# A change to a kernel

A Trainium2 kernel in raw Bass for eight cores. Each change is traced through the code before it is run; then its result is given, and at the end why.

## The inputs

From the reference program:

~~~python
kernel_name = 'mk_seq_preln_d1_jaxref_2048_329c16'
~~~

The reference program's inputs, by name, type and shape, before any split over the cores:

~~~text
L0_attn_hidden_states: float32 [4, 2048, 2048]
L0_attn_in_proj_w: float32 [5152, 2048]
L0_attn_conv_w: float32 [3072, 4]
L0_attn_conv_b: float32 [3072]
L0_attn_dt_bias: float32 [32]
L0_attn_A_log: float32 [32]
L0_attn_D: float32 [32]
L0_attn_ssm_norm_w: float32 [2048]
L0_attn_out_proj_w: float32 [2048, 2048]
L0_attn_input_ln_w: float32 [2048]
L0_attn_post_ln_w: float32 [2048]
L0_attn_gate_w: float32 [8192, 2048]
L0_attn_up_w: float32 [8192, 2048]
L0_attn_down_w: float32 [2048, 8192]
L0_ffn_w_gate: float32 [8192, 2048]
L0_ffn_w_up: float32 [8192, 2048]
L0_ffn_w_down: float32 [2048, 8192]
~~~

## The kernel

This version passes the check below. Parts that the changes do not touch are left out, as marked.

~~~python
import numpy as np
import concourse.bass as bass
import concourse.mybir as mybir
from concourse.bass_utils import run_bass_kernel_spmd
from concourse.alu_op_type import AluOpType as OP
F32 = mybir.dt.float32
BF16 = mybir.dt.bfloat16
I32 = mybir.dt.int32
I16 = mybir.dt.int16
AF = mybir.ActivationFunctionType
AX = mybir.AxisListType
D = 2048
T = 1024
# ... lines 14 to 31 left out
ROT = [[] for _ in range(112)]
# ... lines 33 to 37 left out
INPUTS = (
    ("xT", [D, TN]), ("xprevT", [D, TN]), ("winT", [41, 128, 2048]),
    ("woutT", [16, 128, 2048]), ("wgT", [64, 128, 2048]),
    ("wuT", [64, 128, 2048]), ("wdT", [16, 128, 8192]),
# ... lines 42 to 63 left out
PLACES = (
# ... lines 65 to 79 left out
    ("xt7", 164, 128, 2048, F32), ("xt8", 172, 128, 2048, F32),
    ("sq0", 124, 128, 512, F32), ("sq1", 126, 128, 512, F32),
    ("rscr", 128, 32, T, F32), ("rdtv", 132, 32, T, F32),
    ("rL", 136, 32, T, F32), ("rwl", 140, 32, T, F32),
    ("wxp", 144, 128, 2048, BF16), ("xb", 148, 128, 8 * T, BF16),
    ("wr0", 164, 128, 2048, BF16), ("wr1", 168, 128, 2048, BF16),
    ("wr2", 172, 128, 2048, BF16), ("wr3", 176, 128, 2048, BF16),
    ("rg0", 180, 128, 1028, BF16), ("rg1", 182.0625, 128, 1028, BF16),
    ("rg2", 184.125, 128, 1028, BF16), ("expL", 186.25, 96, T, F32),
    ("H", 190.25, 128, 1024, F32), ("lnt0", 194.25, 128, 512, F32),
    ("lnt1", 196.25, 128, 512, F32), ("ddiag", 198.25, 128, 2048, BF16),
    ("zeros32", 202.25, 32, Q, F32), ("xtp1", 124, 128, 1024, BF16),
    ("cs", 32, 128, 16 * T, BF16), ("P", 64, 128, 128, F32),
    ("bsw", 68, 128, 4 * T, BF16), ("lfl", 76, 24, 32 * Q, BF16),
    ("cc", 84, 128, 16 * T, BF16), ("ya", 116, 128, 16 * T, BF16),
    ("L3", 116, 32, 3 * T, BF16), ("wl2", 144, 32, 2 * T, BF16),
    ("pexp", 126, 64, 128, F32), ("selblk", 76, 96, 2048, F32),
    ("xtb1", 180, 128, 1024, BF16), ("wl3", 182, 96, T, BF16),
    ("onesel", 184, 24, 1024, BF16),
    ("e0", 186.25, 128, 512, BF16), ("e1", 187.25, 128, 512, BF16),
    ("gt0", 188.25, 128, 512, BF16), ("gt1", 189.25, 128, 512, BF16),
    ("Hb0", 194.25, 128, 1024, BF16), ("Hb1", 196.25, 128, 1024, BF16),
    ("wxt0", 0, 128, 2048, BF16), ("wxt1", 4, 128, 2048, BF16),
    ("tmpH", 8, 128, 512, F32), ("sqr0", 10, 128, 512, F32), ("sqr1", 12, 128, 512, F32),
    ("wo4", 148, 128, 2048, BF16), ("wo5", 152, 128, 2048, BF16),
    ("wo6", 156, 128, 2048, BF16), ("wo7", 160, 128, 2048, BF16),
# ... lines 106 to 112 stand in the diff
    ("wd1", 37, 128, 2048, BF16), ("wd2", 41, 128, 2048, BF16),
    ("wd3", 45, 128, 2048, BF16), ("g4", 113, 128, 16 * T, BF16),
    ("wg0", 181, 128, 2048, BF16), ("wu0", 185, 128, 2048, BF16),
    ("wg1", 189, 128, 2048, BF16), ("wu1", 177, 128, 2048, BF16),
# ... lines 117 to 122 stand in the diff
    ("p5t0", 191, 128, 512, F32), ("p5t1", 193, 128, 512, F32),
    ("xqt0", 44, 128, 512, F32), ("xqt1", 46, 128, 512, F32),
    ("run0", 195, 128, 512, F32), ("run1", 197, 128, 512, F32),
    ("dg1", 199, 128, 512, F32), ("scbc0", 201, 128, 512, F32),
    ("part0", 36, 128, 512, F32), ("part1", 38, 128, 512, F32),
    ("scbc1", 40, 128, 512, F32), ("cols", 48, 128, 128, F32),
    ("tqg0", 32, 128, 2048, BF16), ("tqu0", 36, 128, 2048, BF16),
    ("tqg1", 40, 128, 2048, BF16), ("tqu1", 44, 128, 2048, BF16),
    ("wt0", 177, 128, 1024, F32), ("wt1", 181, 128, 1024, F32),
    ("wt2", 185, 128, 1024, F32), ("wt3", 189, 128, 1024, F32),
    ("utmp", 193, 128, 512, F32),
    ("stg0", 195, 128, T, BF16), ("stg1", 197, 128, T, BF16),
    ("gsbc0", 201, 128, 512, F32), ("gsbc1", 199, 128, 512, F32),
    ("z8", 49, 128, 64 * T, BF16),
    ("td", 0, 128, 16 * 1024, BF16),
    ("maxc", 32, 128, 128, F32),
    ("qt0", 36, 128, 512, I16), ("qt1", 37, 128, 512, I16),
    ("dg2", 38, 128, 512, F32),
    ("zbc0", 40, 128, 512, F32), ("zbc1", 42, 128, 512, F32),
    ("ebc0", 44, 128, 512, F32), ("ebc1", 46, 128, 512, F32),
    ("fdw0", 177, 128, 1024, F32), ("fdw1", 181, 128, 1024, F32),
    ("fdw2", 185, 128, 1024, F32), ("fdw3", 189, 128, 1024, F32),
        ("h2t0", 197, 128, 512, F32), ("h2t1", 199, 128, 512, F32),
    ("tmp7", 201, 128, 512, F32),
)
GROUPS = ([("dt" if k < 0 else "xb", k, 0, n) for n in range(2) for k in range(-1, 8)]
# ... lines 149 to 152 left out
FIRST = {}
# ... lines 154 to 158 left out
OUT = [x for m in range(22) for x in ((m, 0), (m - 6, 1)) if 0 <= x[0] < 16]
# ... lines 160 to 167 left out
class Prog:
    def __init__(self):
# ... lines 170 to 175 left out
        self.pb = [nc.alloc_psum_tensor(f"pb{i}", [128, 512], F32) for i in range(8)]
# ... lines 177 to 179 left out
        for n, _, s in CAST_CONSTS:
# ... lines 181 to 184 left out
        b["hal"] = nc.alloc_sbuf_tensor("c_hal", [128, 48], BF16)
        b["tail"] = nc.alloc_sbuf_tensor("c_tail", [128, 24], BF16)
        b["le"] = nc.alloc_sbuf_tensor("c_le", [32, 8], F32)
        b["abc3"] = nc.alloc_sbuf_tensor("c_abc3", [128, 16], F32)
        b["onesm"] = nc.alloc_sbuf_tensor("c_onesm", [128, 128], F32)
        base = (nc.sbuf_base + 63) // 64 * 64
        for n, kb, p, c, dt in PLACES:
            b[n] = nc.alloc_sbuf_tensor_at(n, [p, c], dt, offset=base + int(kb * KB))
        self.b = {n: t[:] for n, t in b.items()}
        self.sems = {}
    def s(self, name):
        if name not in self.sems:
            self.sems[name] = self.nc.alloc_semaphore(name)
        return self.sems[name]
    def bar(self, e, c):
        e.drain().then_inc(self.s("stage"), 1)
        e.wait_ge(self.s("stage"), 5 * c.up("stage"))
    def sync_program(self, e):
        b, h, s, c = self.b, self.h, self.s, Count()
        for n, _, _ in CONSTS:
            e.dma_start(out=b[n], in_=h[n]).then_inc(s("const_ld"), 16)
        e.wait_ge(s("const_ld"), 16 * len(CONSTS))
        self.bar(e, c)
        self.sync_mixer(e)
        e.wait_ge(s("rs_norm4"), 32)
        for m in range(16):
            if m >= 2:
                e.wait_ge(s("p4_add"), m - 1)
            e.dma_start(out=b[f"p3x{m % 2}"], in_=h["xT"][m * 128:(m + 1) * 128, 3:TN]).then_inc(s(f"p4_ld{m % 2}"), 16)
            for j in range(4 * m, 4 * m + 4):
                self.sync_mean(e, j)
        for j in range(64, 384):
            self.sync_mean(e, j)
        for m in range(16):
            e.wait_ge(s("dn_ev"), 96 + 2 * (m + 1))
            e.dma_start(out=h["sch2"][m * 128:(m + 1) * 128, :], in_=b["r2a"][:, m * T:(m + 1) * T]).then_inc(s("h2_st"), 16)
        e.wait_ge(s("gu_mm"), 128)
        for i in range(256):
            m, q = divmod(i, 4)
            if i == 3:
                e.wait_ge(s("p5_nrm"), 32)
            if i >= 4:
                e.wait_ge(s("q_w"), i - 3)
            e.dma_start(out=b[f"wt{i % 4}"], in_=h["fgT" if q < 2 else "fuT"][m, :, (q % 2) * 1024:(q % 2 + 1) * 1024]).then_inc(s(f"tw_ld{i % 4}"), 16)
        io = self.down_io()
        for i in range(8 * len(VISITS)):
            m, q = VISITS[i // 8][0], i % 8
            if i < 4:
                e.wait_ge(s("q_w"), 253 + i)
            else:
                e.wait_ge(s("q_td"), i - 3)
            e.dma_start(out=b[f"fdw{i % 4}"], in_=h["fdT"][m, :, q * 1024:(q + 1) * 1024]).then_inc(s(f"tw_ld{i % 4}"), 16)
            if i == 4:
                e.wait_ge(s("z_st1"), 16 * 64)
                e.wait_ge(s("ev_g"), 128)
                self.sync_h2(e, 0)
# ... lines 241 to 261 left out
    def sync_h2(self, e, g):
        m, n0 = self.group(g)
        e.dma_start(out=self.b[f"h2t{g % 2}"], in_=self.h["sch2"][m * 128:(m + 1) * 128, n0:n0 + 512]).then_inc(self.s(f"h2_ld{g % 2}"), 16)
    def sync_down(self, e, x):
        s = self.s
        _, kind, g = x
# ... lines 268 to 270 left out
        else:
            m, n0 = self.group(g)
            e.wait_ge(s("d_out"), g + 1)
            e.dma_start(out=self.h["outT"][m * 128:(m + 1) * 128, n0:n0 + 512], in_=self.b[f"h2t{g % 2}"]).then_inc(s(f"out_st{g % 2}"), 16)
# ... lines 275 to 283 left out
    def sync_mixer(self, e):
        b, h, s = self.b, self.h, self.s
        for q in range(16):
# ... lines 287 to 289 left out
            elif q == 13:
                e.wait_ge(s("x_nrm"), 32)
            elif q == 15:
# ... lines 293 to 306 left out
            for k in range(3):
                e.dma_start(out=b["lfl"][3 * i + k:3 * i + k + 1, :].rearrange("p (h q) -> p h q", h=32),
                            in_=b["L3"][0:32, k * T + i * Q:k * T + i * Q + Q]).then_inc(s("lfl_ld"), 16)
        e.wait_ge(s("cv_out"), len(UNITS))
        for par in range(2):
            e.dma_start(out=b["bsw"][64 * par:64 * par + 64, :],
                        in_=b["xb"][64 - 64 * par:128 - 64 * par, 4 * T:8 * T]).then_inc(s("bsw_ld"), 16)
        e.wait_ge(s("wl_sp"), 3)
        for k in range(2):
            e.dma_start(out=b["wl3"][32 + 32 * k:64 + 32 * k, :], in_=b["wl2"][0:32, k * T:(k + 1) * T]).then_inc(s("wl3_ld"), 16)
        e.wait_ge(s("sc_y"), 64)
        for i, (m, n) in enumerate(OUT):
            if i >= 3:
                e.wait_ge(s("op_ev"), i - 2)
            e.dma_start(out=b[f"lnl{i % 3}"], in_=h["scln"][m * 128:(m + 1) * 128, 512 * n:512 * n + 512]).then_inc(s(f"lnl_ld{i % 3}"), 16)
    def sync_ln_store(self, e, i):
        n, m = divmod(i, 16)
        e.wait_ge(self.s("ln_rd"), i + 1)
        e.dma_start(out=self.h["scln"][m * 128:(m + 1) * 128, 512 * n:512 * n + 512],
                    in_=self.b[f"lnt{i % 2}"]).then_inc(self.s(f"ln_st{i % 2}"), 16)
    def gpsimd_program(self, e):
        b, h, s, c = self.b, self.h, self.s, Count()
        for n, src, _ in CAST_CONSTS + CAST_PLACED:
            e.dma_start(out=b[n], in_=h[src]).then_inc(s("const_ldg"), 16)
        e.wait_ge(s("const_ldg"), 16 * len(CAST_CONSTS + CAST_PLACED))
        self.bar(e, c)
# ... lines 333 to 350 stand in the diff
            for par in range(2):
# ... lines 352 to 357 stand in the diff
        e.dma_start(out=b["wdt"].rearrange("p (j c) -> p j c", j=16),
                    in_=h["winT"][40].rearrange("p (j c) -> p j c", j=16)[:, :, 0:32]).then_inc(s("wres_a"), 16)
        for k in range(8):
            e.dma_start(out=b["wres"][:, k * 2048:(k + 1) * 2048], in_=h["winT"][16 + k]).then_inc(s("wres_a" if k < 3 else "wres_b"), 16)
        for i in range(32):
            n, m = divmod(i, 16)
            if m == 0:
                e.wait_ge(s("st_rr"), 3 + n)
            e.wait_ge(s("x_sub"), 32 + i + 1)
            if i >= 2:
                e.wait_ge(s(f"ln_st{i % 2}"), 16 * (i // 2))
            q = 8 + i // 4
            e.tensor_tensor(b[f"lnt{i % 2}"], b[f"xt{XT[q]}"][:, (m % 4) * 512:(m % 4 + 1) * 512], b["rr"],
                            OP.mult).then_inc(s("ln_rd"), 1)
        e.wait_ge(s("ln_rd"), 32)
        e.wait_ge(s("x_nrm"), 64)
        for k in range(4):
            self.gpsimd_ring(e, k)
        e.wait_ge(s("rw_L"), 2)
        e.wait_ge(s("rw_w"), 2)
        e.wait_ge(s("x_nrm"), 64)
        self.gpsimd_split(e, b["rL"], [b["L3"][:, k * T:(k + 1) * T] for k in range(3)], "L3_sp")
        for k in range(4, 20):
            self.gpsimd_ring(e, k)
        e.wait_ge(s("cv_out"), len(UNITS))
        e.dma_start(out=b["onesel"], in_=h["onesel"]).then_inc(s("osel_ld"), 16)
        self.gpsimd_split(e, b["rwl"], [b["wl3"][0:32, :]] + [b["wl2"][:, k * T:(k + 1) * T] for k in range(2)], "wl_sp")
        for k in range(20, 36):
            self.gpsimd_ring(e, k)
        e.wait_ge(s("wT_cp"), 2)
        e.wait_ge(s("ip_mm"), len(GROUPS))
        for i in range(NCH - 1):
            e.wait_ge(s("xt_cp"), 9 + i)
            if i >= 2:
                e.wait_ge(s("sc_st"), 2 * (i - 1))
            self.weighted(e, f"xtb{i % 2}", i, f"wxt{i % 2}").then_inc(s("sc_wx"), 1)
        for j in range(16):
            self.gpsimd_ssm(e, 0, j)
        e.wait_ge(s("sc_ymm"), 64)
        for k in range(36, 40):
# ... lines 398 to 405 stand in the diff
        return f"wo{(k - 32) % 8}"
    def gpsimd_ring(self, e, k):
        s = self.s
        if 4 <= k < 36:
            p = k - 4
            e.wait_ge(s("ip_mm"), FIRST[("c", p, 1, 1)] + 1 if p < 16 else FIRST[("z", p - 16, 1, 1)] + 1)
        if k >= 40:
            e.wait_ge(s("op_mm"), OUT.index((k - 40, 1)) + 1)
        src = self.h["winT"][24 + k if k < 16 else k - 16] if k < 32 else self.h["woutT"][k - 32]
        e.dma_start(out=self.b[self.ring(k)], in_=src).then_inc(s(f"{self.ring(k)}_ld"), 16)
    def gpsimd_split(self, e, src, parts, done):
        b, s = self.b, self.s
        for k, p in enumerate(parts):
            e.tensor_copy(p, src).then_inc(s(done), 1)
            e.drain()
            if k < 2:
# ... lines 422 to 427 stand in the diff
        y = b["ya"][:, j * T + 512 * n:j * T + 512 * n + 512]
        e.tensor_scalar(y, y, b["ssmw"][:, j:j + 1], None, OP.mult).then_inc(s("y_sc"), 1)
    def tensor_program(self, e):
        b, s, c, pb = self.b, self.s, Count(), self.pb
        self.bar(e, c)
        self.tensor_mixer(e)
        for qt in range(4):
            for m in range(16):
                e.wait_ge(s(f"gu_ld{m % 2}"), 32 * (8 * qt + m // 2 + 1))
                for ni, (n0, nsz) in enumerate(HALVES):
                    g = 32 * qt + 2 * m + ni
                    if g < 2:
                        e.wait_ge(s("rs_norm4"), 16 * (ni + 1))
                    else:
                        e.wait_ge(s("gu_ev"), g - 1)
                    for p, w in ((0, "wg"), (1, "wu")):
                        for j in range(16):
                            i = e.matmul(pb[p + 4 * ni][:, 0:512], b[f"{w}{m % 2}"][:, j * 128:(j + 1) * 128],
                                         b["rms2"][:, j * T + n0:j * T + n0 + 512], start=(j == 0), stop=(j == 15))
                    i.then_inc(s("gu_mm"), 1)
            for m in range(16):
                e.wait_ge(s(f"wd_ld{m % 4}"), 16 * (4 * qt + m // 4 + 1))
                for ni, (n0, nsz) in enumerate(HALVES):
                    g = 32 * qt + 2 * m + ni
                    if g >= 2:
                        e.wait_ge(s("dn_ev"), g - 1)
                    for j in range(16):
                        if m == 0:
                            e.wait_ge(s("gu_ev"), 32 * qt + 2 * j + ni + 1)
# ... lines 457 to 465 stand in the diff
            e.wait_ge(s(f"z_st{par}"), 16 * 64)
        for k in range(64):
            self.tensor_h64max(e, k, 0)
        self.tensor_tokrow(e, c, "dg2")
        self.tensor_tokrow(e, c, "dg2")
        for k in range(4):
            self.tensor_h64(e, 64 + k, 0)
        g = 0
        for v, (m, ns) in enumerate(VISITS):
            for n in ns:
                if g >= 2:
                    e.wait_ge(s("d_ps"), g - 1)
                if n:
                    e.wait_ge(s("zq"), 128)
                for j in range(64):
                    if j % 8 == 0:
                        e.wait_ge(s("q_td"), 8 * v + j // 8 + 1)
                    if v == 0:
                        if j < 60:
                            self.tensor_h64(e, 68 + j, 0)
                        e.wait_ge(s("zq"), j + 1)
                    p = (8 * v + j // 8) % 16
                    i = e.matmul(pb[4 + g % 2][:, 0:512], b["td"][:, p * 1024 + (j % 8) * 128:p * 1024 + (j % 8) * 128 + 128],
                                 b["z8"][:, j * T + n * 512:j * T + n * 512 + 512], start=(j == 0), stop=(j == 63))
                    if j % 8 == 7 and n == ns[-1]:
                        i.then_inc(s("t_d"), 1)
                    elif j == 63:
                        i.then_inc(s("d_mm"), 1)
                    if 1 <= v < EARLY and j % 4 == 3:
                        for kind, u in ROT[16 * (v - 1) + j // 4]:
                            if kind == "max":
                                self.tensor_h64max(e, 128 + u, 512)
                            elif kind == "quant":
                                self.tensor_h64(e, 192 + u, 512)
                            else:
                                self.tensor_tokrow(e, c, "dg2")
                g += 1
        self.bar(e, c)
# ... lines 504 to 517 stand in the diff
        for ni, (n0, nsz) in enumerate(HALVES):
            e.wait_ge(s("p5_nrm"), 16 * (ni + 1))
            for ip in range(16):
                g = 16 * ni + ip
                if g == 0:
                    e.wait_ge(s("l5_rd"), 1)
                if g >= 4:
                    e.wait_ge(s("h1_cp"), g - 3)
                for j, k in enumerate(sorted(range(16), key=lambda k: -H16[ip, k])):
                    o = 0 if H16[ip, k] > 0 else 128
                    i = e.matmul(pb[g % 4][:, 0:512], b["h128pm"][:, o:o + 128],
                                 b["ln2"][:, k * T + n0:k * T + n0 + 512], start=(j == 0), stop=(j == 15))
                i.then_inc(s("h1_mm"), 1)
                if g == 2:
                    self.tensor_means(e)
                if g == 17:
                    self.tensor_tokmax(e, c, "run0", "h1_max", 4)
                if g == 18:
                    self.tensor_tokrow(e, c, "dg1")
                if g == 20:
                    self.tensor_tokrow(e, c, "dg1")
    def tensor_tokmax(self, e, c, run, ready, n):
        s = self.s
        e.wait_ge(s(ready), n)
        if c.at("tk_row"):
            e.wait_ge(s("tk_cp"), c.at("tk_row"))
# ... lines 544 to 547 left out
    def tensor_tokrow(self, e, c, diag):
# ... lines 549 to 553 left out
        e.matmul(self.pb[6][:, 0:512], self.b["onesm"], self.b[diag][:, 0:512], start=True, stop=True).then_inc(s("tk_row"), 1)
    def tensor_gu6(self, e, c):
        b, s, pb = self.b, self.s, self.pb
        for m in range(65):
            if m < 64:
                for ni, (n0, nsz) in enumerate(HALVES):
                    for wi, tq in enumerate(("tqg", "tqu")):
# ... lines 561 to 574 left out
                        for j in range(16):
                            i = e.matmul(pb[wi + 2 * ni][:, 0:512], b[f"{tq}{m % 2}"][:, j * 128:(j + 1) * 128],
                                         b["xq"][:, j * T + n0:j * T + n0 + 512], start=(j == 0), stop=(j == 15))
# ... lines 578 to 582 left out
    def tensor_h128(self, e, m):
        b, s, pb = self.b, self.s, self.pb
        for ni, (n0, nsz) in enumerate(HALVES):
# ... lines 586 to 588 left out
            e.matmul(pb[4 + ni][:, 0:512], b["h128pm"][:, 0:128], b[f"stg{m % 2}"][:, n0:n0 + 512],
                     start=True, stop=True).then_inc(s("h128_mm"), 1)
    def tensor_h64(self, e, u, n0):
        b, s, pb = self.b, self.s, self.pb
        k = u % 64
        self.tensor_h64bank(e, u)
        e.matmul(pb[u % 4][:, 0:512], b["h64d"], b["z8"][:, k * T + n0:k * T + n0 + 512],
                 start=True, stop=True).then_inc(s("h64_mm"), 1)
    def tensor_h64max(self, e, u, n0):
        b, s, pb = self.b, self.s, self.pb
        tb, q = divmod(u % 64, 16)
        self.tensor_h64bank(e, u)
        for k in range(4):
            o = (4 * q + k) * T + n0 + tb * 128
# ... lines 603 to 609 left out
        b, s, pb = self.b, self.s, self.pb
# ... lines 611 to 642 left out
    def tensor_sums(self, e, hn, m0, m1):
        b, s, pb = self.b, self.s, self.pb
# ... lines 645 to 647 left out
        for m in range(m0, m1):
# ... lines 649 to 651 left out
            e.matmul(pb[pa][:, 0:512], b["onesm"], b[f"xt{XT[q]}"][:, (m % 4) * 512:(m % 4 + 1) * 512],
                     start=(m == 0), stop=(m == 15))
            e.wait_ge(s("x_sq"), i + 1)
            e.matmul(pb[pq][:, 0:512], b["onesm"], b[f"sq{i % 2}"], start=(m == 0), stop=(m == 15)).then_inc(s("st_mm"), 1)
    def tensor_groups(self, e, g0, g1):
        b, s, pb = self.b, self.s, self.pb
        for g in range(g0, g1):
# ... lines 659 to 670 left out
            for j in range(16):
# ... lines 672 to 674 left out
                elif kind == "xb":
# ... lines 676 to 701 left out
        b, s, pb = self.b, self.s, self.pb
# ... lines 703 to 712 left out
    def tensor_cscale(self, e, k):
# ... lines 714 to 717 left out
        elif k == 0:
# ... lines 719 to 723 left out
    def tensor_scan(self, e):
        b, s, pb = self.b, self.s, self.pb
        last = len(GROUPS)
        e.wait_ge(s("ip_ev"), last - 2)
# ... lines 728 to 736 left out
        self.tensor_groups(e, last - 2, last - 1)
        self.tensor_bc(e, 0)
        self.tensor_groups(e, last - 1, last)
# ... lines 740 to 758 left out
        b, s, pb = self.b, self.s, self.pb
# ... lines 760 to 773 left out
        b, s, pb = self.b, self.s, self.pb
# ... lines 775 to 788 left out
    def tensor_y(self, e, i, g):
        b, s, pb = self.b, self.s, self.pb
# ... lines 791 to 794 left out
        elif k == 0:
# ... lines 796 to 823 left out
                             b[f"wxt{i % 2}"][:, g * 256 + par * 128:g * 256 + par * 128 + 128], start=True, stop=True)
        x.then_inc(s("sc_st"), 1)
    def tensor_rs(self, e, j):
        s = self.s
        e.wait_ge(s("rs_sq"), j + 1)
        if j == 16:
            e.wait_ge(s("rs_sd"), 1)
        e.matmul(self.pb[6][:, 0:512], self.b["onesm"], self.b[f"sqr{j % 2}"], start=(j % 16 == 0),
                 stop=(j % 16 == 15)).then_inc(s("rs_mm"), 1)
    def tensor_outproj(self, e):
        b, s, pb = self.b, self.s, self.pb
        e.wait_ge(s("sc_y"), 64)
        rs = 16
        for g, (m, n) in enumerate(OUT):
            if g >= 3:
                e.wait_ge(s("op_ev"), g - 2)
            if n == 0:
                w = self.ring(32 + m)
                e.wait_ge(s(f"{w}_ld"), 16 * (9 + m // 8 if w[:2] == "wr" else m // 8 + 1))
            e.wait_ge(s("y_sc"), 16 * (n + 1))
            w = self.ring(32 + m)
            for j in range(16):
                i = e.matmul(pb[g % 3][:, 0:512], b[w][:, j * 128:(j + 1) * 128],
                             b["ya"][:, j * T + 512 * n:j * T + 512 * n + 512], start=(j == 0), stop=(j == 15))
            i.then_inc(s("op_mm"), 1)
            for _ in range(4):
# ... lines 850 to 864 stand in the diff
        e.memset(b["zeros32"], 0.0)
        e.memset(b["onesb"], 1.0)
        e.memset(b["onesm"], 1.0)
        e.memset(b["magic"][:, 0:1], MAGIC)
        e.memset(b["magic"][:, 1:2], -MAGIC)
        e.memset(b["magic"][:, 2:3], EPS)
        e.memset(b["magic"][:, 3:4], EPS * EPS)
        self.bar(e, c)
        e.wait_ge(s("aexp"), 1)
        e.tensor_single_scalar(b["aexp"], b["aexp"], -1.0, OP.mult)
        self.vector_mixer(e)
        for qt in range(4):
            for m in range(16):
                for ni, (n0, nsz) in enumerate(HALVES):
                    g = 32 * qt + 2 * m + ni
                    e.wait_ge(s("gu_silu"), g + 1)
                    if qt and m == 0:
                        e.wait_ge(s("dn_mm"), 32 * qt)
                    e.tensor_tensor(b["g4"][:, m * T + n0:m * T + n0 + 512], b[f"stile{ni}"], pb[1 + 4 * ni][:, 0:512], OP.mult).then_inc(s("gu_ev"), 1)
                if qt == 0:
                    e.wait_ge(s(f"p4_ld{m % 2}"), 16 * (m // 2 + 1))
                    r2 = b["r2a"][:, m * T:(m + 1) * T]
                    e.tensor_tensor(r2, r2, b[f"p3x{m % 2}"], OP.add).then_inc(s("p4_add"), 1)
            for m in range(16):
                for ni, (n0, nsz) in enumerate(HALVES):
                    e.wait_ge(s("dn_mm"), 32 * qt + 2 * m + ni + 1)
                    r2 = b["r2a"][:, m * T + n0:m * T + n0 + 512]
                    e.tensor_tensor(r2, r2, pb[2 + ni][:, 0:512], OP.add).then_inc(s("dn_ev"), 1)
# ... lines 893 to 920 left out
    def vector_rot(self, e, c, w):
        b = self.b
        for kind, u in ROT[w]:
            if kind == "max":
                self.vector_zmax(e, 1, u)
            elif kind == "quant":
                self.vector_zpr(e, 1, u)
        if w == 48:
            self.vector_diag(e, "dg2", self.vector_zscale(e, c, 1)[0])
        if w == 51:
            self.vector_tokrow(e, c, b["zbc1"])
            self.vector_diag(e, "dg2", b["cols"][:, 52:56])
        if w == 53:
            self.vector_tokrow(e, c, b["ebc1"])
    def vector_means(self, e):
        b, s, abc = self.b, self.s, self.b["abc3"]
        e.wait_ge(s("p0_act"), 384)
        for w in range(3):
            src = b["p0colA"][:, 128 * w:128 * w + 128] if w < 2 else b["p0colB"]
            i = e.reduce_sum(b["p0tot"][:, w:w + 1], src, axis=AX.X)
        i.then_inc(s("p0_tot"), 1)
        e.wait_ge(s("p0_sum"), 1)
        e.tensor_scalar(abc[:, 6:9], self.pb[6][:, 0:3], float(np.float32(1.0 / (8192.0 * 2048.0))), EPS, OP.mult, OP.max)
        e.drain()
        e.tensor_single_scalar(abc[:, 0:3], abc[:, 6:9], 0.5, OP.mult)
        e.tensor_single_scalar(abc[:, 3:6], abc[:, 6:9], -0.5, OP.mult)
        e.tensor_single_scalar(abc[:, 9:10], abc[:, 8:9], -1.0, OP.mult)
        e.reciprocal(abc[:, 10:11], abc[:, 8:9])
        e.reciprocal(abc[:, 12:14], abc[:, 6:8])
# ... lines 950 to 956 stand in the diff
            e.drain()
            e.tensor_tensor(sq, mean, mean, OP.mult)
            e.drain()
            x = e.scalar_tensor_tensor(rstd, pb[ni][:, 0:512], 1.0 / 2048.0, sq, OP.mult, OP.subtract)
            x.then_inc(s("l5_var"), 1)
        e.drain().then_inc(s("l5_rd"), 1)
        for ni in range(2):
            e.wait_ge(s("l5_sd"), ni + 1)
            e.reciprocal(b["rb"][:, ni * 512:ni * 512 + 512], b["rb"][:, ni * 512:ni * 512 + 512])
            e.drain()
            if ni == 0:
                for m in range(16):
                    self.vector_ln2(e, 0, m)
                self.vector_means(e)
    def vector_ln2(self, e, ni, m):
        b, n0 = self.b, 512 * ni
        e.tensor_tensor(b[f"p5t{m % 2}"], b["r2a"][:, m * T + n0:m * T + n0 + 512], b["mb"][:, n0:n0 + 512], OP.subtract)
        e.drain()
        e.tensor_tensor(b["ln2"][:, m * T + n0:m * T + n0 + 512], b[f"p5t{m % 2}"], b["rb"][:, n0:n0 + 512],
                        OP.mult).then_inc(self.s("p5_nrm"), 1)
    def vector_rot1(self, e, c):
        b, s = self.b, self.s
        for ip in range(16):
            self.vector_ln2(e, 1, ip)
            if ip % 4 == 3:
# ... lines 982 to 1004 left out
        ni, q = divmod(g, 4)
# ... lines 1006 to 1042 left out
    def vector_tokrow(self, e, c, dst):
        s = self.s
        e.wait_ge(s("tk_row"), c.up("tk_row"))
        e.tensor_copy(dst, self.pb[6][:, 0:512]).then_inc(s("tk_cp"), 1)
        e.drain()
    def vector_xq(self, e, ni, k):
# ... lines 1049 to 1052 left out
        e.tensor_scalar(b["xq"][:, o:o + 512], tmp, MAGIC, MAGIC, OP.add, OP.subtract).then_inc(self.s("xq_q"), 1)
# ... lines 1054 to 1118 left out
    def vector_zpr(self, e, ni, k):
# ... lines 1120 to 1125 left out
        e.tensor_tensor(b[f"qt{a % 2}"], self.pb[u % 4][:, 0:512], b[f"zbc{ni}"], OP.mult).then_inc(s("z_pr"), 1)
# ... lines 1127 to 1133 left out
    def vector_down(self, e, v, last):
        b, s = self.b, self.s
        ns = VISITS[v][1]
        n = ns[last]
        g = sum(len(x[1]) for x in VISITS[:v]) + (len(ns) - 1 if last else 0)
        if last:
            e.wait_ge(s("t_d"), 8 * (v + 1))
        else:
            e.wait_ge(s("d_mm"), sum(len(x[1]) - 1 for x in VISITS[:v]) + 1)
# ... lines 1143 to 1145 left out
        e.tensor_tensor(b[f"h2t{g % 2}"], b["tmp7"], b[f"h2t{g % 2}"], OP.add).then_inc(s("d_out"), 1)
        e.drain()
    def vector_mixer(self, e):
        b, s, pb = self.b, self.s, self.pb
# ... lines 1150 to 1209 left out
        b, s, pb = self.b, self.s, self.pb
# ... lines 1211 to 1241 left out
    def vector_conv(self, e, u):
# ... lines 1243 to 1245 left out
        last = FIRST[("xb" if k < 8 else "c", k if k < 8 else k - 8, half, n if half == 0 else 1)]
        e.wait_ge(s("ip_ev"), last + 1)
        if half == 0 and n == 0:
            e.memset(rg[:, 0:3], 0.0)
        elif k < 8:
# ... lines 1251 to 1256 left out
        e.tensor_scalar(acc, rg[:, 0:W], w[:, 0:1], b["convb"][:, k:k + 1], OP.mult, OP.add)
        for t in (1, 2, 3):
            e.drain()
            x = e.scalar_tensor_tensor(acc, rg[:, t:t + W], w[:, t:t + 1], acc, OP.mult, OP.add)
        x.then_inc(s("cv_acc"), 1)
    def vector_rows(self, e, half):
# ... lines 1263 to 1267 left out
        e.scalar_tensor_tensor(dtv, scr, 0.0, wl, OP.max, OP.add)
# ... lines 1269 to 1273 left out
        for i in range(NCH):
            x = e.tensor_tensor_scan(L[:, i * Q:(i + 1) * Q], scr[:, i * Q:(i + 1) * Q], b["zeros32"], 0.0, OP.add, OP.add)
# ... lines 1276 to 1278 left out
        if half == 0:
            e.tensor_copy(le.rearrange("p (i q) -> p i q", q=1), L3[:, :, Q - 1:Q])
            for i in range(6, -1, -1):
                e.drain()
                e.tensor_tensor(le[:, i:i + 1], le[:, i:i + 1], le[:, i + 1:i + 2], OP.add)
# ... lines 1284 to 1303 left out
        b, s, pb = self.b, self.s, self.pb
# ... lines 1305 to 1324 left out
    def vector_state(self, e, i, hf):
# ... lines 1326 to 1334 left out
        e.tensor_tensor(H, b["tmpH"], self.pb[7][:, 0:512], OP.add).then_inc(s("sc_h"), 1)
        e.drain()
    def vector_outproj(self, e):
        b, s, pb = self.b, self.s, self.pb
        e.wait_ge(s("rs_sd"), 1)
        e.reciprocal(b["rbc0"], b["rbc0"])
        e.drain()
        n1, last0 = OUT.index((0, 1)), OUT.index((15, 0))
        for g, (m, n) in enumerate(OUT):
            if g == n1:
                e.wait_ge(s("rs_sd"), 2)
                e.reciprocal(b["rbc1"], b["rbc1"])
                e.drain()
            e.wait_ge(s("op_mm"), g + 1)
            tmp = b[f"tmpo{g % 2}"]
            e.tensor_tensor(tmp, pb[g % 3][:, 0:512], b[f"rbc{n}"], OP.mult)
            e.drain()
            e.wait_ge(s(f"lnl_ld{g % 3}"), 16 * (g // 3 + 1))
            e.tensor_tensor(b["r2a"][:, m * T + 512 * n:m * T + 512 * n + 512], tmp, b[f"lnl{g % 3}"], OP.add).then_inc(s("op_ev"), 1)
            k = g - last0 - 4
            if 0 <= k < 4:
                self.vector_rms2(e, 0, 4 * k, 4 * k + 4)
        self.vector_rms2(e, 1, 0, 16)
    def vector_rms2(self, e, n, m0, m1):
        b, s = self.b, self.s
        if m0 == 0:
            e.wait_ge(s("r2_sd"), n + 1)
            e.reciprocal(b[f"rb2{n}"], b[f"rb2{n}"])
# ... lines 1363 to 1368 stand in the diff
        b, h, s, c, pb = self.b, self.h, self.s, Count(), self.pb
        e.wait_ge(s("const_ld"), 16 * len(CONSTS))
        e.activation(b["aexp"], b["alog"], AF.Exp).then_inc(s("aexp"), 1)
        self.bar(e, c)
        self.scalar_mixer(e)
        for qt in range(4):
            for k in range(32):
                g, ni = 32 * qt + k, k % 2
                e.wait_ge(s("gu_mm"), g + 1)
                if g >= 2:
                    e.wait_ge(s("gu_ev"), g - 1)
                e.activation(b[f"stile{ni}"], pb[4 * ni][:, 0:512], AF.Silu).then_inc(s("gu_silu"), 1)
                self.scalar_mean(e, 48 * qt + k)
            if qt < 3:
                for k in range(32, 48):
                    self.scalar_mean(e, 48 * qt + k)
# ... lines 1385 to 1391 stand in the diff
            e.wait_ge(s("l5_var"), ni + 1)
            rb = b["rb"][:, ni * 512:ni * 512 + 512]
            e.activation(rb, rb, AF.Sqrt, bias=b["magic"][:, 2:3]).then_inc(s("l5_sd"), 1)
        for g in range(32):
            e.wait_ge(s("h1_mm"), g + 1)
            o = (g % 16) * T + 512 * (g // 16)
            e.activation(b["Y1"][:, o:o + 512], pb[g % 4][:, 0:512], AF.Identity).then_inc(s("h1_cp"), 1)
            if g in (20, 22, 24, 26):
                self.scalar_round6(e, (g - 20) // 2)
        for m in range(64):
            if m + 1 < 64:
                self.scalar_round6(e, 4 * m + 4)
            self.scalar_silu6(e, m, 0)
            if m + 1 < 64:
                self.scalar_round6(e, 4 * m + 5)
            if m:
                self.scalar_rot128(e, m - 1)
            if m + 1 < 64:
                self.scalar_round6(e, 4 * m + 6)
            self.scalar_silu6(e, m, 1)
            if m + 1 < 64:
                self.scalar_round6(e, 4 * m + 7)
        self.scalar_rot128(e, 63)
        self.scalar_td(e, 0)
        self.scalar_td(e, 1)
        for k in range(64):
# ... lines 1418 to 1437 left out
    def scalar_zq(self, e, a):
# ... lines 1439 to 1441 left out
        e.activation(b["z8"][:, o:o + 512], b[f"qt{a % 2}"], AF.Identity).then_inc(s("zq"), 1)
# ... lines 1443 to 1462 left out
        for ni in range(2):
            e.wait_ge(s("h128_mm"), 2 * m + ni + 1)
            e.activation(stg[:, ni * 512:ni * 512 + 512], self.pb[4 + ni][:, 0:512], AF.Identity).then_inc(s("h128_ev"), 1)
    def scalar_mixer(self, e):
        b, s, pb = self.b, self.s, self.pb
# ... lines 1468 to 1483 left out
        self.scalar_sd(e, 3)
        for i in range(NCH):
            if i >= 2:
                e.wait_ge(s("prev_mm"), i - 1)
            self.scalar_turn(e, "xtb0" if i % 2 == 0 else "xtp1", i)
            if i % 2:
                self.scalar_groups(e, 18 + i // 2, 19 + i // 2)
        zg = FIRST[("z", 0, 1, 0)]
        for g in range(22, zg):
            self.scalar_groups(e, g, g + 1)
            if g == 22:
                self.scalar_rows(e, 1)
            if g == 27:
                self.scalar_rowse(e, 1)
            if g == 29:
                e.wait_ge(s("H0"), 1)
                e.wait_ge(s("ln_st0"), 16 * 16)
                e.activation(b["Hb0"], b["H"], AF.Identity).then_inc(s("Hb_cp"), 1)
        self.scalar_conv(e, len(UNITS) - 1)
        e.wait_ge(s("lfl_ld"), 16 * 24)
        self.scalar_groups(e, zg, len(GROUPS) - 2)
        self.scalar_scan(e)
        e.wait_ge(s("rs_mm"), 16)
        self.scalar_rms(e, pb[6], "rbc0").then_inc(s("rs_sd"), 1)
        for j in range(16, 32):
# ... lines 1509 to 1523 stand in the diff
        e.wait_ge(s("st_rd"), hn + 1)
        e.activation(b["rrho"], b["var"], AF.Sqrt, scale=1.0 + EPS, bias=b["magic"][:, 3:4])
        if hn == 3:
            e.wait_ge(s("ln_rd"), 16)
        if hn >= 2:
            e.activation(b["rr"], b["var"], AF.Sqrt, bias=b["magic"][:, 2:3])
        e.drain().then_inc(s("st_sd"), 1)
    def scalar_rms(self, e, ps, dst):
        b = self.b
        return e.activation(b[dst], ps[:, 0:512], AF.Sqrt, scale=1.0 / 2048.0, bias=b["magic"][:, 2:3])
    def scalar_squares(self, e, hn, m0, m1):
        b, s = self.b, self.s
        for m in range(m0, m1):
            i = 16 * hn + m
            q = i // 4
            e.wait_ge(s(f"in_ld{XT[q]}"), 16 * XLD[q])
            if i >= 2:
                e.wait_ge(s("st_mm"), i - 1)
            e.activation(b[f"sq{i % 2}"], b[f"xt{XT[q]}"][:, (m % 4) * 512:(m % 4 + 1) * 512], AF.Square).then_inc(s("x_sq"), 1)
    def scalar_groups(self, e, g0, g1, hn=0):
        b, s, pb = self.b, self.s, self.pb
        for g in range(g0, g1):
            kind, k, half, n = GROUPS[g]
            e.wait_ge(s("ip_mm"), g + 1)
            ps = pb[self.bank(g)]
# ... lines 1549 to 1552 left out
            elif kind == "z":
# ... lines 1554 to 1573 left out
            elif kind in ("xb", "c") and u == 16 and n == 1:
# ... lines 1575 to 1577 left out
    def scalar_conv(self, e, u):
# ... lines 1579 to 1586 left out
        dst = b["xb"][:, k * T:(k + 1) * T] if k < 8 else b["cc"][:, (k - 8) * T:(k - 7) * T]
        if half == 0:
            dst = dst[:, 512 * n:512 * n + 512]
        e.activation(dst, b[f"acc{u % 2}"][:, 0:W], AF.Silu).then_inc(s("cv_out"), 1)
# ... lines 1591 to 1616 left out
        b, s, pb = self.b, self.s, self.pb
# ... lines 1618 to 1640 left out
    def scalar_rs(self, e, j):
# ... lines 1642 to 1646 left out
        e.activation(b[f"sqr{j % 2}"], b["ya"][:, blk * T + 512 * n:blk * T + 512 * n + 512], AF.Square).then_inc(s("rs_sq"), 1)
# ... lines 1648 to 1661 left out
def _host_prepare(inputs):
# ... lines 1663 to 1666 left out
    consts = {
        "winT": _tile_w(winp),
        "woutT": _tile_w(np.asarray(inputs["L0_attn_out_proj_w"], f32)),
        "wgT": _tile_w(np.asarray(inputs["L0_attn_gate_w"], f32)),
        "wuT": _tile_w(np.asarray(inputs["L0_attn_up_w"], f32)),
# ... lines 1672 to 1754 left out
~~~

## The check

Each version is built for the chip and then run in the instruction-level simulator with its race detector on. The run must end, and the outputs must be finite and agree with the reference within bounds. A version can fail by a data race, a semaphore race, a deadlock, NaN or inf, wrong values, a read of memory that it has not written, or a refusal by the build. The simulator fills memory that was never written with NaN and refuses most reads of bytes that still belong to an earlier tile. The race detector takes semaphore waits and drains, with what follows from them, as order. Queue order serves between TensorE's matmuls and transposes, except in the row-tile case below; on another engine it does not order a compute instruction's write after an earlier compute instruction's read, whatever the distance. It also counts as data races, when nothing orders them, two engines on one PSUM bank and 32-partition quadrant, reads included; two matmuls from different row tiles of one tiling mode into one bank and quadrant; and two Pool instructions in which different Q7 cores both read or both write the same 16 partitions, the cores being counted from each operand's start partition. A wait on an engine's compute instruction covers its earlier compute instructions. Most reads of SBUF or PSUM bytes last written under another tensor's name are refused, padding included.

## Change 1, to the kernel above

~~~diff
--- before.py
+++ after.py
@@ -106,7 +106,8 @@
     ("lnl0", 32, 128, 512, F32), ("lnl1", 34, 128, 512, F32), ("lnl2", 36, 128, 512, F32),
     ("tmpo0", 38, 128, 512, F32), ("tmpo1", 40, 128, 512, F32),
     ("s2q0", 42, 128, 512, F32), ("s2q1", 44, 128, 512, F32),
-    ("rbc1", 46, 128, 512, F32), ("rbc0", 113, 128, 512, F32),
+    ("s2q2", 28, 128, 512, F32), ("s2q3", 30, 128, 512, F32),
+    ("rbc1", 46, 128, 512, F32), ("r2q0", 199, 128, 512, F32), ("r2q1", 201, 128, 512, F32), ("rbc0", 113, 128, 512, F32),
     ("rb20", 195, 128, 512, F32), ("rb21", 197, 128, 512, F32),
     ("r2a", 49, 128, 16 * T, F32),
     ("rms2", 0, 128, 16 * T, BF16), ("wd0", 33, 128, 2048, BF16),
@@ -117,6 +118,7 @@
     ("p3x0", 145, 128, T, F32), ("p3x1", 149, 128, T, F32),
     ("stile0", 193, 128, 512, BF16), ("stile1", 194, 128, 512, BF16),
     ("l5sq0", 0, 128, T, F32), ("l5sq1", 4, 128, T, F32),
+    ("l5ax", 8, 128, T, F32), ("l5aq", 12, 128, T, F32),
     ("ln2", 0, 128, 16 * T, BF16), ("xq", 0, 128, 16 * T, BF16),
     ("mb", 40, 128, T, F32), ("rb", 44, 128, T, F32),
     ("Y1", 113, 128, 16 * T, F32),
@@ -333,18 +335,17 @@
         self.gpsimd_mixer(e)
         for qt in range(4):
             for m in range(16):
-                i = 16 * qt + m
-                if m >= 2 or qt:
-                    e.wait_ge(s("gu_mm"), 2 * (i - 1))
-                elif m == 1:
-                    e.wait_ge(s("op_mm"), 32)
-                e.dma_start(out=b[f"wg{i % 2}"], in_=h["wgT"][i]).then_inc(s(f"gu_ld{i % 2}"), 16)
-                e.dma_start(out=b[f"wu{i % 2}"], in_=h["wuT"][i]).then_inc(s(f"gu_ld{i % 2}"), 16)
+                if m or qt:
+                    self.gpsimd_gu(e, 16 * qt + m)
             for m in range(16):
                 i = 16 * qt + m
                 if i >= 4:
                     e.wait_ge(s("dn_mm"), 2 * (i - 3))
                 e.dma_start(out=b[f"wd{i % 4}"], in_=h["wdT"][m, :, qt * 2048:(qt + 1) * 2048]).then_inc(s(f"wd_ld{i % 4}"), 16)
+                if qt == 3 and m >= 5:
+                    self.gpsimd_sums5(e, m - 4)
+        self.gpsimd_sums5(e, 12)
+        self.gpsimd_sums5(e, 13)
         e.wait_ge(s("h2_st"), 256)
         for m in range(64):
             e.wait_ge(s("h128_ev"), 2 * m + 2)
@@ -352,6 +353,22 @@
                 e.dma_start(out=b["z8"][64 * par + m:64 * par + m + 1, :].rearrange("p (j t) -> p j t", j=64),
                             in_=b[f"stg{m % 2}"][par:128:2, :]).then_inc(s(f"z_st{m % 2}"), 16)
         self.bar(e, c)
+    def gpsimd_gu(self, e, i):
+        b, h, s = self.b, self.h, self.s
+        if i >= 2:
+            e.wait_ge(s("gu_mm"), 2 * (i - 1))
+        elif i == 1:
+            e.wait_ge(s("op_mm"), 32)
+        e.dma_start(out=b[f"wg{i % 2}"], in_=h["wgT"][i]).then_inc(s(f"gu_ld{i % 2}"), 16)
+        e.dma_start(out=b[f"wu{i % 2}"], in_=h["wuT"][i]).then_inc(s(f"gu_ld{i % 2}"), 16)
+    def gpsimd_sums5(self, e, m):
+        b, s = self.b, self.s
+        e.wait_ge(s("dn_ev"), 96 + 2 * (m + 1))
+        e.wait_ge(s("l5_sq"), m + 1)
+        x0, q0 = (b["r2a"][:, 0:T], b["l5sq0"]) if m == 1 else (b["l5ax"], b["l5aq"])
+        e.drain()
+        e.tensor_tensor(b["l5ax"], x0, b["r2a"][:, m * T:(m + 1) * T], OP.add)
+        e.tensor_tensor(b["l5aq"], q0, b[f"l5sq{m % 2}"], OP.add).then_inc(s("l5_ac"), 1)
     def gpsimd_mixer(self, e):
         b, h, s = self.b, self.h, self.s
         e.wait_ge(s("in_ld3"), 16)
@@ -398,8 +415,16 @@
             self.gpsimd_ring(e, k)
         for j in range(16):
             self.gpsimd_ssm(e, 1, j)
-        for k in range(40, 48):
-            self.gpsimd_ring(e, k)
+        for g in range(len(OUT) + 3):
+            if g < len(OUT) and OUT[g][1] and OUT[g][0] < 8:
+                self.gpsimd_ring(e, 40 + OUT[g][0])
+            if g == OUT.index((9, 1)):
+                self.gpsimd_gu(e, 0)
+            if g >= 3 and 1 <= OUT[g - 3][0] < 14:
+                m, n = OUT[g - 3]
+                e.wait_ge(s("r2_sq"), g - 2)
+                e.drain()
+                e.tensor_tensor(b[f"r2q{n}"], b[f"r2q{n}"], b[f"s2q{self.squared(g - 3) % 4}"], OP.add).then_inc(s("r2_ac"), 1)
     def ring(self, k):
         if k < 32 or (k - 32) % 8 < 4:
             return f"wr{k % 4}"
@@ -422,6 +447,8 @@
                 e.tensor_tensor(b["rscr"], src, p, OP.subtract)
                 e.drain()
                 src = b["rscr"]
+    def squared(self, g):
+        return sum(m > 0 for m, _ in OUT[:g])
     def gpsimd_ssm(self, e, n, j):
         b, s = self.b, self.s
         e.wait_ge(s("rs_sq"), 16 * n + j + 1)
@@ -457,9 +484,11 @@
                         i = e.matmul(pb[2 + ni][:, 0:512], b[f"wd{m % 4}"][:, j * 128:(j + 1) * 128],
                                      b["g4"][:, j * T + n0:j * T + n0 + 512], start=(j == 0), stop=(j == 15))
                     i.then_inc(s("dn_mm"), 1)
-                if qt == 3 and m:
-                    self.tensor_stats5(e, m - 1)
-        self.tensor_stats5(e, 15)
+        e.wait_ge(s("l5_ac"), 13)
+        self.tensor_stats5(e, b["l5ax"], b["l5aq"], True, False)
+        for m in (14, 15):
+            e.wait_ge(s("l5_sq"), m + 1)
+            self.tensor_stats5(e, b["r2a"][:, m * T:(m + 1) * T], b[f"l5sq{m % 2}"], False, m == 15)
         self.tensor_rot1(e, c)
         self.tensor_gu6(e, c)
         for par in range(2):
@@ -504,14 +533,11 @@
     def tensor_means(self, e):
         e.wait_ge(self.s("p0_tot"), 1)
         e.matmul(self.pb[6][:, 0:3], self.b["onesm"], self.b["p0tot"], start=True, stop=True).then_inc(self.s("p0_sum"), 1)
-    def tensor_stats5(self, e, m):
-        b, s, pb = self.b, self.s, self.pb
-        e.wait_ge(s("l5_sq"), m + 1)
+    def tensor_stats5(self, e, x, q, first, last):
+        b, s, pb = self.b, self.s, self.pb
         for ni, (n0, nsz) in enumerate(HALVES):
-            e.matmul(pb[4 + ni][:, 0:512], b["onesm"], b["r2a"][:, m * T + n0:m * T + n0 + 512],
-                     start=(m == 0), stop=(m == 15))
-            i = e.matmul(pb[ni][:, 0:512], b["onesm"], b[f"l5sq{m % 2}"][:, n0:n0 + 512],
-                         start=(m == 0), stop=(m == 15))
+            e.matmul(pb[4 + ni][:, 0:512], b["onesm"], x[:, n0:n0 + 512], start=first, stop=last)
+            i = e.matmul(pb[ni][:, 0:512], b["onesm"], q[:, n0:n0 + 512], start=first, stop=last)
         i.then_inc(s("l5_mm"), 1)
     def tensor_rot1(self, e, c):
         b, s, pb = self.b, self.s, self.pb
@@ -850,15 +876,23 @@
                 if rs < 32:
                     self.tensor_rs(e, rs)
                     rs += 1
-            if g >= 4:
-                self.tensor_rs2(e, g - 4)
-        for g in range(28, 32):
-            self.tensor_rs2(e, g)
-    def tensor_rs2(self, e, g):
+            if g == OUT.index((15, 0)) + 1:
+                self.tensor_rs2(e, 0, 0)
+                self.tensor_rs2(e, 0, 14)
+            if g == OUT.index((15, 0)) + 2:
+                self.tensor_rs2(e, 0, 15)
+        for m in (0, 14, 15):
+            self.tensor_rs2(e, 1, m)
+    def tensor_rs2(self, e, n, m):
         s = self.s
-        m, n = OUT[g]
-        e.wait_ge(s("r2_sq"), g + 1)
-        e.matmul(self.pb[3 + n][:, 0:512], self.b["onesm"], self.b[f"s2q{g % 2}"], start=(m == 0),
+        if m == 0:
+            e.wait_ge(s("r2_ac"), sum(1 <= x < 14 for x, _ in OUT[:OUT.index((13, n)) + 1]))
+            q = f"r2q{n}"
+        else:
+            g = OUT.index((m, n))
+            e.wait_ge(s("r2_sq"), g + 1)
+            q = f"s2q{self.squared(g) % 4}"
+        e.matmul(self.pb[3 + n][:, 0:512], self.b["onesm"], self.b[q], start=(m == 0),
                  stop=(m == 15)).then_inc(s("r2_mm"), 1)
     def vector_program(self, e):
         b, s, c, pb = self.b, self.s, Count(), self.pb
@@ -950,7 +984,7 @@
         e.drain().then_inc(s("abc_rd"), 1)
     def vector_norm2(self, e):
         b, s, pb = self.b, self.s, self.pb
-        e.wait_ge(s("l5_mm"), 16)
+        e.wait_ge(s("l5_mm"), 3)
         for ni, (n0, nsz) in enumerate(HALVES):
             mean, rstd, sq = b["mb"][:, n0:n0 + 512], b["rb"][:, n0:n0 + 512], b[f"p5t{ni}"]
             e.tensor_single_scalar(mean, pb[4 + ni][:, 0:512], 1.0 / 2048.0, OP.mult)
@@ -1363,6 +1397,8 @@
             e.drain()
         for m in range(m0, m1):
             o = m * T + 512 * n
+            if m == 14 and n == 0:
+                e.wait_ge(s("r2_ac"), 26)
             e.scalar_tensor_tensor(b["rms2"][:, o:o + 512], b["r2a"][:, o:o + 512], b["wpost"][:, m:m + 1], b[f"rb2{n}"],
                                    OP.mult, OP.mult).then_inc(s("rs_norm4"), 1)
     def scalar_program(self, e):
@@ -1385,7 +1421,7 @@
         for m in range(16):
             e.wait_ge(s("dn_ev"), 96 + 2 * (m + 1))
             if m >= 2:
-                e.wait_ge(s("l5_mm"), m - 1)
+                e.wait_ge(s("l5_ac"), max(m - 2, 1))
             e.activation(b[f"l5sq{m % 2}"], b["r2a"][:, m * T:(m + 1) * T], AF.Square).then_inc(s("l5_sq"), 1)
             self.scalar_mean(e, 176 + m)
         for ni in range(2):
@@ -1509,15 +1545,23 @@
             self.scalar_rs(e, j)
         e.wait_ge(s("rs_mm"), 32)
         self.scalar_rms(e, pb[6], "rbc1").then_inc(s("rs_sd"), 1)
+        free = [("r2_ac", 0)] * 4
+        ac = 0
         for g, (m, n) in enumerate(OUT):
             e.wait_ge(s("op_ev"), g + 1)
-            if g >= 2:
-                e.wait_ge(s("r2_mm"), g - 1)
-            e.activation(b[f"s2q{g % 2}"], b["r2a"][:, m * T + 512 * n:m * T + 512 * n + 512], AF.Square).then_inc(s("r2_sq"), 1)
+            dst = f"r2q{n}"
+            if m:
+                k = self.squared(g) % 4
+                dst = f"s2q{k}"
+                if free[k][1]:
+                    e.wait_ge(s(free[k][0]), free[k][1])
+                ac += m < 14
+                free[k] = ("r2_ac", ac) if m < 14 else ("r2_mm", 3 * n + m - 12)
+            e.activation(b[dst], b["r2a"][:, m * T + 512 * n:m * T + 512 * n + 512], AF.Square).then_inc(s("r2_sq"), 1)
             if g == OUT.index((15, 0)) + 2:
-                e.wait_ge(s("r2_mm"), g - 1)
+                e.wait_ge(s("r2_mm"), 3)
                 self.scalar_rms(e, pb[3], "rb20").then_inc(s("r2_sd"), 1)
-        e.wait_ge(s("r2_mm"), 32)
+        e.wait_ge(s("r2_mm"), 6)
         self.scalar_rms(e, pb[4], "rb21").then_inc(s("r2_sd"), 1)
     def scalar_sd(self, e, hn):
         b, s = self.b, self.s
~~~

### Trace

1. The hunks, in order.
 - PLACES adds s2q2 (28–30 KB), s2q3 (30–32), r2q0 (199–201), r2q1 (201–203), l5ax (8–12) and l5aq (12–16).
 - The Pool gate/up loads move into gpsimd_gu; i = 0 moves into the out-projection loop. gpsimd_sums5 adds running sums (l5_ac).
 - The tail of gpsimd_mixer mixes ring loads with adds into r2q (r2_ac). squared() numbers the s2q slots.
 - tensor_stats5 runs three times instead of sixteen; tensor_rs2 runs six times instead of 32.
 - vector_norm2 waits l5_mm 3, and vector_rms2 gains an r2_ac 26 wait.
 - The scalar squares take new waits.

2. Order of OUT. (0,0)..(5,0) are entries 0–5. For 6 ≤ m ≤ 15, (m,0) is entry 2m−6 and (m−6,1) is entry 2m−5. So (0,1)=7, (13,0)=20, (14,0)=22, (15,0)=24, (9,1)=25, and (10,1)..(15,1)=26–31.

3. Slots. squared(g) counts entries with m > 0 before g: g=1 gives 0, g=22 gives 20 (s2q0), g=24 gives 22 (s2q2), g=28 gives 26 (s2q2), g=29 gives 27 (s2q3), g=30 gives 28 (s2q0), g=31 gives 29 (s2q1). Scalar, Pool and Tensor use the same function, so writer and readers agree on the name.

4. Is s2q reuse guarded? Scalar keeps `free[k]`, with `ac` counting 1 ≤ m < 14 in OUT order, which is the Pool order. Slot 0 at g=1 records r2_ac 1, and its next user (squared 4, g=5) waits for it. (14,0) records r2_mm 2, waited for at g=26; (15,0) records r2_mm 3, waited for at g=28. Tensor issues (0,0),(14,0),(15,0) as r2_mm 1–3 and n = 1 as 4–6, which matches `3 * n + m - 12`. Closed.

5. The accumulator r2q. Scalar writes r2q0 at g=0. The first Pool add, at loop g=4 for entry 1, waits r2_sq 2, which covers entry 0. r2q1 is written at entry 7 and first read for entry 9 under r2_sq 10. Each add has `e.drain()` before it, which orders the in-place chain. Tensor reads r2q0 after r2_ac = 13 + 6 = 19, the count up to entry 20, where the last n = 0 add lies. For n = 1 the count up to entry 29 is 26. No add touches the buffer after its read.

6. Which bytes lie under r2q? ddiag spans 198.25–202.25 and zeros32 starts at 202.25. Is an earlier access still open when scalar writes at g=0? That write waits op_ev 1, hence op_mm 1, which covers the earlier Tensor and Vector instructions. The ddiag reader's lines are left out; a Tensor or Vector reader is covered. The end, 203 KB, equals that of the existing scbc0, so space does not grow.

7. s2q2 and s2q3 lie in rms2 blocks 14 and 15 (2 KB each, at 28 and 30 KB). Could Vector overwrite a square still in use? rms2 for n = 0, m = 12..15 runs at g=31. Before m=14 it waits `r2_ac` 26. The last users are entry 28 (s2q2) and entry 29 (s2q3), both Pool reads within those 26 adds, and the Pool waits on r2_sq cover scalar's writes. The Tensor read of s2q2 for (15,0) is r2_mm 3, which precedes r2_sd 1, which Vector awaited. Entries 30 and 31 use s2q0 and s2q1, at 42–46 KB. All overwrites are ordered.

8. Can that wait deadlock? By g=31 Vector has raised op_ev to 32, so scalar can square entry 29. The r2_sd 1 wait at g=28 needs scalar at g=26 (op_ev 27) and r2_mm 3. Tensor reaches the third after g=26, and its r2_ac 19 needs only Pool loop g=23, whose last ring wait is op_mm 22 at g=21. Ring 40 is issued at loop g=7, and Tensor needs it at entry 10; before it in this loop Pool needs r2_sq 4, and the ring load itself waits op_mm 8. Ring 47 at g=21 needs r2_sq 18 and serves entry 24. Nothing circles.

9. gpsimd_gu(0) at g=25 still has no wait of its own, but it follows ring 47, whose wait is op_mm 22, as its old place did. wg0 and wu0 (181–189) miss r2q. `if m or qt` skips the second issue, and i = 1 keeps op_mm 32.

10. The wd DMAs write 33–49 KB over s2q0 and s2q1. Pool queue order would not protect Pool's own earlier reads. The chain does: r2_ac 26 → Vector rms2 → rs_norm4 → Tensor gu → gu_mm, awaited by Pool in gpsimd_gu before the first wd. Tensor's reads of s2q precede gu_mm on its own queue.

11. sums5 runs m = 1..11 inside qt = 3 and then 12 and 13, so l5_ac reaches 13. At m=1 the inputs are r2a block 0, l5sq0, r2a block 1 and l5sq1, under dn_ev 100 and l5_sq 2. Later trips read l5ax and l5aq after a drain. Is l5sq reuse guarded? Scalar m=2 and 3 wait l5_ac 1, since sums5(1) reads both; m=4 waits 2; m=15 waits 13, when sums5(13) has read l5sq1. Each matches.

12. Do these waits stall the wd loads for ever? sums5(1) stands after wd i=53, which waits dn_mm 100. dn_ev 100 and l5_sq 2 then need no later wd. sums5(11) follows the last wd. sums5(2) needs l5_sq 3, which needs l5_ac 1, already given. The scalar_mean body is left out, but its call order is unchanged.

13. The bytes of l5ax and l5aq (8–16 KB) belonged to rms2, whose reads end with qt = 3's gu matmuls, before dn_ev. ln2 overwrites them after l5_mm 3, which follows Tensor's l5_ac 13 wait, so Pool's reads are ordered too. The printed r2a readers on Pool are covered the same way.

14. tensor_stats5: the first call starts, 14 continues, 15 stops; one l5_mm each gives 3. Banks 0, 1, 4 and 5 were drained by gu_ev, awaited at dn m=0. rs2 uses banks 3 and 4 with start at m=0 and stop at 15, beside output banks 0–2 and bank 6. Blocks 14 and 15 of r2a reach Tensor through l5_sq after dn_ev.

15. Legality: the Pool adds are fp32 in SBUF with no PSUM operand; the Trainium skill's PSUM page forbids GpSimd there, and none occurs. All operands start at partition 0. Summing before the ones-matmul changes only fp32 rounding.

16. Forecast: the riskiest new access is s2q2/s2q3 inside rms2, closed by `e.wait_ge(s("r2_ac"), 26)` with r2_sd. No fault was found in the printed lines; what remains is an unseen reader under the new places.

Verdict before the run: it passes the check (chance of passing: 88 in 100).

### Result

The version passed the check. It also gave the right result on a Trainium2 chip.

## Why change 1 passed

A near version read memory that it had not written, or went out of bounds:

~~~text
RuntimeError: Attempt to read data for sbuf tensor ya_102 (id: 90) accessed memory that's potentially conflicting with
  - s2q2_132 (line 194, 
~~~

From that version to this one:

~~~diff
--- before.py
+++ after.py
@@ -107,5 +107,5 @@
     ("tmpo0", 38, 128, 512, F32), ("tmpo1", 40, 128, 512, F32),
     ("s2q0", 42, 128, 512, F32), ("s2q1", 44, 128, 512, F32),
-    ("s2q2", 144, 128, 512, F32), ("s2q3", 146, 128, 512, F32),
+    ("s2q2", 28, 128, 512, F32), ("s2q3", 30, 128, 512, F32),
     ("rbc1", 46, 128, 512, F32), ("r2q0", 199, 128, 512, F32), ("r2q1", 201, 128, 512, F32), ("rbc0", 113, 128, 512, F32),
     ("rb20", 195, 128, 512, F32), ("rb21", 197, 128, 512, F32),
@@ -213,6 +213,4 @@
             if m >= 2:
                 e.wait_ge(s("p4_add"), m - 1)
-            elif m == 0:
-                e.wait_ge(s("r2_mm"), 6)
             e.dma_start(out=b[f"p3x{m % 2}"], in_=h["xT"][m * 128:(m + 1) * 128, 3:TN]).then_inc(s(f"p4_ld{m % 2}"), 16)
             for j in range(4 * m, 4 * m + 4):
@@ -1400,4 +1398,6 @@
         for m in range(m0, m1):
             o = m * T + 512 * n
+            if m == 14 and n == 0:
+                e.wait_ge(s("r2_ac"), 26)
             e.scalar_tensor_tensor(b["rms2"][:, o:o + 512], b["r2a"][:, o:o + 512], b["wpost"][:, m:m + 1], b[f"rb2{n}"],
                                    OP.mult, OP.mult).then_inc(s("rs_norm4"), 1)
~~~

The most delicate place is the new pair s2q2 (28–30) and s2q3 (30–32), which share bytes with rms2 blocks 14 and 15. Scalar writes them and Pool's adds read them until entries 28 and 29, while Vector is about to write rms2. Before m = 14, n = 0, `e.wait_ge(s("r2_ac"), 26)` makes Vector wait for all 26 Pool adds, 13 per half. Tensor's read of s2q2 for (15,0) is covered by r2_mm 3 and then r2_sd 1.

The near version had `("s2q2", 144, 128, 512, F32)` and s2q3 at 146. There ya, at 116 with 16 × T bf16, ends at 148, so the pair covered ya blocks 14 and 15. Every out-projection group reads those blocks at `b["ya"][:, j * T + 512 * n:`. Scalar first writes s2q2 at entry 3, when later groups still need ya. The check's rule on bytes last written under another tensor's name decides it, and the message says so: a read of `ya_102` conflicts with `s2q2_132`. The reader is likely an out-projection matmul; the message does not name the instruction. Moving the pair to 28–32 removes the overlap with ya and creates the one with rms2, which the added wait covers. A version with the move but without that wait: not run.

The trace in hindsight. The forecast was right. Step 7 decided it: it found the overlap with rms2 blocks 14 and 15 and closed it with r2_ac 26 and r2_sd 1. Recounted and holding: entries 7, 20, 24, 25 and 29 of OUT; slots 0 and 2 for (14,0) and (15,0); r2_ac 19 and 26; dn_mm 100 at i = 53; l5_ac 13. Step 6 rested on left-out readers of ddiag, step 12 on the left-out scalar_mean body. Step 7 did not ask what lay at 28–32 before the squares, with part of PLACES unprinted; the pass settles that doubt and both of those under the check, and the chip gave the right result.

To carry over. When scratch buffers are added at fixed offsets in a hand-placed memory map, check each against every buffer still read during its life, and against the next owner of its bytes, whose first write must wait for the last scratch read.
